# A change to a kernel

A Trainium2 kernel in Tile for eight cores. Each change is traced through the code before it is run; then its result is given, and at the end why.

## The inputs

From the reference program:

~~~python
kernel_name = 'mk_adj_ffn_d1_adj_r2_e09bed'
~~~

The reference program's inputs, by name, type and shape, before any split over the cores:

~~~text
x: bfloat16 [128, 128, 256]
adj: bfloat16 [128, 128]
L0_gnn_Wq: bfloat16 [256, 256]
L0_gnn_bq: bfloat16 [256]
L0_gnn_Wk: bfloat16 [256, 256]
L0_gnn_bk: bfloat16 [256]
L0_gnn_Wv: bfloat16 [256, 256]
L0_gnn_bv: bfloat16 [256]
L0_gnn_Wo: bfloat16 [256, 256]
L0_gnn_bo: bfloat16 [256]
L0_ffn_Wg: bfloat16 [256, 8]
L0_ffn_bg: bfloat16 [8]
L0_ffn_W1: bfloat16 [8, 256, 384]
L0_ffn_b1: bfloat16 [8, 384]
L0_ffn_W2: bfloat16 [8, 384, 256]
L0_ffn_b2: bfloat16 [8, 256]
~~~

## The kernel

This version passes the check below.

~~~python
import numpy as np
import concourse.bass as bass
from concourse import mybir
BF = mybir.dt.bfloat16
HF = mybir.dt.float16
F32 = mybir.dt.float32
I32 = mybir.dt.int32
U32 = mybir.dt.uint32
ALU = mybir.AluOpType
AF = mybir.ActivationFunctionType
AX = mybir.AxisListType
NB, D, NE, HID = 16, 256, 8, 384
SCALE = float(1.0 / np.sqrt(32.0))
DEN_SCALE = 2.0 ** -14
NSEG = 2
TPS = NB // NSEG
CAP = TPS * 128
BS = 256
NBLK = (2 * CAP - NE) // BS + NE
CAPS = CAP + BS
ROWS = NE * CAPS + BS
def input_shard_spec():
    return {"x": (("core_a", "core_b", "hbm"), None, None)}
def kernel(tc, ins, outs):
    import contextlib
    nc = tc.nc
    out = outs[0]
    g = lambda n: ins["L0_" + n]
    with contextlib.ExitStack() as st:
        st.enter_context(nc.allow_low_precision(reason="integer-valued indices and counts"))
        cst = st.enter_context(tc.sbuf_pool(name="cst", bufs=1))
        wk = st.enter_context(tc.sbuf_pool(name="wk", bufs=2))
        fk = st.enter_context(tc.sbuf_pool(name="fk", bufs=3))
        ast = st.enter_context(contextlib.ExitStack())
        pa = ast.enter_context(tc.psum_pool(name="pa", bufs=1))
        psc = pa.tile([128, 4, 2, 2, 128], F32, name="psc")
        pq = [pa.tile([128, 512], F32, name=f"pq{i}") for i in range(2)]
        pxp = pa.tile([128, 2, D], F32, name="pxp")
        ptt = pa.tile([128, 2, 512], HF, name="ptt")
        ptp = ptt[:, 0, :]
        pta = ptt[:, 1, :].rearrange("p (a n) -> p a n", a=2)
        prr = pq[1][:, 256:512]
        x_sb = cst.tile([128, NB, D], BF, name="x_sb")
        wq = cst.tile([128, 2, D], BF, name="wq")
        wkk = cst.tile([128, 2, D], BF, name="wkk")
        wv = cst.tile([128, 2, D], BF, name="wv")
        wo = cst.tile([128, 2, D], BF, name="wo")
        wg = cst.tile([128, 2, NE], BF, name="wg")
        w1 = cst.tile([128, NE * 2 * HID], BF, name="w1")
        w2 = cst.tile([128, NE * 3 * D], BF, name="w2")
        adj = cst.tile([128, 128], BF, name="adj")
        brow = cst.tile([8, 128], BF, name="brow")
        b1r = cst.tile([NE, HID], BF, name="b1r")
        bo_row = cst.tile([1, D], BF, name="bo_row")
        bg_row = cst.tile([128, NE], BF, name="bg_row")
        xr = ins["x"].rearrange("b t d -> t b d")
        nc.sync.dma_start(out=x_sb[:, 0:2, :], in_=xr[:, 0:2, :])
        nc.scalar.dma_start(out=wq[:], in_=g("gnn_Wq").rearrange("(c p) n -> p c n", p=128))
        nc.sync.dma_start(out=x_sb[:, 2:4, :], in_=xr[:, 2:4, :])
        nc.scalar.dma_start(out=wkk[:], in_=g("gnn_Wk").rearrange("(c p) n -> p c n", p=128))
        nc.sync.dma_start(out=brow[0:2, :], in_=g("gnn_bq").rearrange("(c p) -> c p", p=128))
        nc.sync.dma_start(out=brow[2:4, :], in_=g("gnn_bk").rearrange("(c p) -> c p", p=128))
        nc.sync.dma_start(out=brow[4:6, :], in_=g("gnn_bv").rearrange("(c p) -> c p", p=128))
        nc.scalar.dma_start(out=adj[:], in_=ins["adj"][:, :])
        nc.scalar.dma_start(out=wv[:], in_=g("gnn_Wv").rearrange("(c p) n -> p c n", p=128))
        nc.scalar.dma_start(out=wo[:], in_=g("gnn_Wo").rearrange("(c p) n -> p c n", p=128))
        nc.sync.dma_start(out=bo_row[:], in_=g("gnn_bo").rearrange("(o n) -> o n", o=1))
        nc.sync.dma_start(out=wg[:], in_=g("ffn_Wg").rearrange("(c p) n -> p c n", p=128))
        nc.gpsimd.dma_start(out=bg_row[:], in_=g("ffn_bg").rearrange("(o n) -> o n", o=1).to_broadcast([128, NE]))
        nc.sync.dma_start(out=x_sb[:, 4:8, :], in_=xr[:, 4:8, :])
        nc.sync.dma_start(out=b1r[:], in_=g("ffn_b1")[:, :])
        for k in range(2, 4):
            nc.sync.dma_start(out=x_sb[:, 4 * k:4 * k + 4, :], in_=xr[:, 4 * k:4 * k + 4, :])
        b2all = cst.tile([128, NE * D], BF, name="b2all")
        zt = cst.tile([128, 2 * D], HF, name="zt")
        nc.vector.memset(zt[:].bitcast(F32), 0.0)
        zin = zt[:].rearrange("p (a d) -> p a d", a=2)
        xg = [nc.dram_tensor(f"xg{s}", (ROWS, D), HF) for s in range(NSEG)]
        yg = [nc.dram_tensor(f"yg{s}", (NBLK * BS, D), HF) for s in range(NSEG)]
        def late_loads(dep):
            nc.gpsimd.tensor_copy(w1[:, 0:1], dep)
            nc.gpsimd.tensor_copy(w2[:, 0:1], dep)
            nc.gpsimd.tensor_copy(b2all[:, 0:1], dep)
            for s in range(NSEG):
                nc.sync.dma_start(out=xg[s][NE * CAPS:ROWS, :].rearrange("(p a) d -> p a d", a=2), in_=zin)
            nc.sync.dma_start(out=w1[:].rearrange("p (e c n) -> p e c n", e=NE, c=2), in_=g("ffn_W1").rearrange("e (c p) n -> p e c n", p=128))
            nc.sync.dma_start(out=w2[:].rearrange("p (e c n) -> p e c n", e=NE, c=3), in_=g("ffn_W2").rearrange("e (c p) n -> p e c n", p=128))
            nc.sync.dma_start(out=b2all[:], in_=g("ffn_b2").rearrange("(o e) n -> o (e n)", o=1).to_broadcast([128, NE * D]))
        idh = cst.tile([128, 128], HF, name="idh")
        idb = cst.tile([128, 128], BF, name="idb")
        nc.gpsimd.memset(idb[:], 1.0)
        nc.gpsimd.affine_select(out=idb[:], in_=idb[:], pattern=[[-1, 128]], compare_op=ALU.is_equal,
                                fill=0.0, base=0, channel_multiplier=1)
        nc.vector.tensor_copy(idh[:], idb[:])
        mhalf = cst.tile([128, 4], F32, name="mhalf")
        nc.gpsimd.memset(mhalf[:], -0.5)
        row1 = cst.tile([128, 128], HF, name="row1")
        nc.gpsimd.memset(row1[:], 0.0)
        nc.gpsimd.memset(row1[0:1, :], 1.0)
        bo_f = cst.tile([128, D], HF, name="bo_f")
        nc.gpsimd.memset(bo_f[:], 0.0)
        mb = cst.tile([128, 128], BF, name="mb")
        big = 1e9 / SCALE
        nc.vector.tensor_scalar(out=mb[:], in0=adj[:], scalar1=big, scalar2=-big, op0=ALU.mult, op1=ALU.add)
        ones_h = cst.tile([128, 128], HF, name="ones_h")
        nc.gpsimd.memset(ones_h[:], 1.0)
        tri = cst.tile([128, 128], HF, name="tri")
        nc.gpsimd.affine_select(out=tri[:], in_=ones_h[:], pattern=[[1, 128]], compare_op=ALU.is_gt,
                                fill=0.0, base=0, channel_multiplier=-1)
        iota_e = cst.tile([128, NE], F32, name="iota_e")
        iota_i = cst.tile([128, 64], I32, name="iota_i")
        nc.gpsimd.iota(iota_i[:, 0:NE], pattern=[[1, NE]], base=0, channel_multiplier=0)
        nc.vector.tensor_copy(iota_e[:], iota_i[:, 0:NE])
        iota_b = cst.tile([128, NBLK], F32, name="iota_b")
        nc.gpsimd.iota(iota_i[:, 8:8 + NBLK], pattern=[[1, NBLK]], base=0, channel_multiplier=0)
        nc.vector.tensor_copy(iota_b[:], iota_i[:, 8:8 + NBLK])
        iota_p = cst.tile([128, 1], F32, name="iota_p")
        nc.gpsimd.iota(iota_i[:, 40:41], pattern=[[1, 1]], base=0, channel_multiplier=1)
        nc.vector.tensor_copy(iota_p[:], iota_i[:, 40:41])
        ebase = cst.tile([128, NE], F32, name="ebase")
        nc.vector.tensor_scalar(out=ebase[:], in0=iota_e[:], scalar1=float(CAPS), scalar2=None, op0=ALU.mult)
        b256 = cst.tile([128, NBLK], F32, name="b256")
        nc.vector.tensor_scalar(out=b256[:], in0=iota_b[:], scalar1=float(BS), scalar2=None, op0=ALU.mult)
        i256 = cst.tile([128, CAP // BS], F32, name="i256")
        nc.vector.tensor_scalar(out=i256[:], in0=iota_b[:, 0:CAP // BS], scalar1=float(BS), scalar2=None, op0=ALU.mult)
        le8 = cst.tile([128, NE, NE], F32, name="le8")
        nc.vector.tensor_tensor(out=le8[:], in0=iota_e[:].unsqueeze(1).to_broadcast([128, NE, NE]),
                                in1=iota_e[:].unsqueeze(2).to_broadcast([128, NE, NE]), op=ALU.is_le)
        bT = cst.tile([128, 8], F32, name="bT")
        tb = ptp.bitcast(BF)
        nc.tensor.transpose(tb[:, 0:6], brow[0:6, :], idb[0:6, 0:6])
        nc.vector.tensor_copy(bT[:, 0:6], tb[:, 0:6])
        bvT = cst.tile([128, 2], BF, name="bvT")
        nc.vector.tensor_copy(bvT[:], tb[:, 4:6])
        pb = pq[0]
        for c in range(2):
            nc.tensor.matmul(pb[0:1, 0:D], bvT[:, c:c + 1], wo[:, c, :], start=(c == 0), stop=(c == 1))
        nc.vector.tensor_tensor(out=bo_f[0:1, :], in0=pb[0:1, 0:D], in1=bo_row[:], op=ALU.add)
        x1 = cst.tile([128, NB, D], F32, name="x1")
        oh = cst.tile([128, NB, 2, NE], HF, name="oh")
        posi = cst.tile([128, NB, 2], I32, name="posi")
        gidx = cst.tile([128, NB, 2], I32, name="gidx")
        gt = cst.tile([128, NB, 2], F32, name="gt")
        mxs = cst.tile([128, NB, 8], F32, name="mxs")
        xn = cst.tile([128, NB, D], HF, name="xn")
        v = cst.tile([128, 8, 8, 33], HF, name="v")
        nc.gpsimd.memset(v[:, :, :, 32:33], DEN_SCALE)
        def rstd(mv, n, nm):
            rs = wk.tile([128, n], F32, name="rs" + nm)
            ve = wk.tile([128, n], F32, name="ve" + nm)
            nc.vector.tensor_scalar(out=ve[:], in0=mv[:, :, 1], scalar1=1e-5, scalar2=None, op0=ALU.add)
            nc.gpsimd.tensor_tensor(out=rs[:], in0=ve[:], in1=mhalf[:, 0:n], op=ALU.pow)
            return rs
        mv1, rs1 = {}, {}
        def ln1_stats(n):
            q, j = n // 4, n % 4
            if j == 0:
                mv1[q] = wk.tile([128, 4, 2], F32, name="mva", bufs=3)
            stt = wk.tile([128, 6], F32, name="stta")
            nc.vector.bn_stats(out=stt[:], in_=x_sb[:, n, :])
            nc.vector.bn_aggr(out=mv1[q][:, j, :], in_=stt[:])
            if j == 3:
                rs1[q] = rstd(mv1[q], 4, "a")
        def ln1_apply(q):
            for j in range(4):
                nc.vector.tensor_scalar(out=xn[:, 4 * q + j, :], in0=x_sb[:, 4 * q + j, :], scalar1=mv1[q][:, j, 0:1],
                                        scalar2=rs1[q][:, j:j + 1], op0=ALU.subtract, op1=ALU.mult)
        qkv = {}
        def qkv_group(q, bk):
            xnT = wk.tile([128, 2, 512], HF, name="xnT")
            qT = wk.tile([128, 2, 512], HF, name="qT")
            kT = wk.tile([128, 2, 512], HF, name="kT")
            qkv[q] = (qT, kT)
            def tr(c):
                for j in range(4):
                    nc.tensor.transpose(ptp[:, 128 * j:128 * j + 128], xn[:, 4 * q + j, 128 * c:128 * c + 128], idh[:])
                nc.vector.tensor_copy(xnT[:, c, :], ptp)
            def proj_qk(w, dst, b0, c):
                po = bk[b0 + c]
                for k in range(2):
                    nc.tensor.matmul(po, w[:, k, 128 * c:128 * c + 128], xnT[:, k, :], start=(k == 0), stop=(k == 1))
                nc.scalar.activation(dst[:, c, :], po, AF.Identity, bias=bT[:, b0 + c:b0 + c + 1])
            def proj_v(jj):
                po = bk[4 + jj]
                for j in range(2):
                    for k in range(2):
                        nc.tensor.matmul(po[:, D * j:D * j + D], xnT[:, k, 128 * (2 * jj + j):128 * (2 * jj + j) + 128], wv[:, k, :],
                                         start=(k == 0), stop=(k == 1))
                vs = 4 * (q % 2) + 2 * jj
                nc.scalar.copy(v[:, vs:vs + 2, :, 0:32], po.rearrange("p (j h d) -> p j h d", j=2, h=8))
            return [lambda: tr(0), lambda: tr(1), lambda: proj_qk(wq, qT, 0, 0), lambda: proj_qk(wq, qT, 0, 1),
                    lambda: proj_qk(wkk, kT, 2, 0), lambda: proj_qk(wkk, kT, 2, 1), lambda: proj_v(0), lambda: proj_v(1)]
        Es = {}
        def scores(n):
            qT, kT = qkv[n // 4]
            t0, hb = 128 * (n % 4), n % 2
            for r in range(4):
                nc.tensor.matmul(psc[:, r, hb], mb[:], idb[:].unsqueeze(1).to_broadcast([128, 2, 128]),
                                 start=True, stop=False, skip_group_check=True)
            for c in range(2):
                for r in range(4):
                    nc.tensor.matmul(psc[:, r, hb, c, :], kT[32 * r:32 * r + 32, c, t0:t0 + 128],
                                     qT[32 * r:32 * r + 32, c, t0:t0 + 128], start=False,
                                     stop=(c == 1), skip_group_check=True)
            E_ = wk.tile([128, 4, 2, 128], BF, name="E_", bufs=3)
            nc.scalar.activation(E_[:], psc[:, :, hb], AF.Exp, scale=SCALE)
            Es[n] = E_
        ans = {}
        def attnv(n):
            E_ = Es.pop(n)
            hb = n % 2
            nm = psc[:, :, hb].rearrange("p r c n -> p r (c n)")[:, :, 0:66].rearrange("p r (c d) -> p r c d", c=2)
            for c in range(2):
                for r in range(4):
                    nc.tensor.matmul(nm[:, r, c, :], E_[:, r, c, :], v[:, n % 8, 4 * c + r, :], start=True, stop=True, skip_group_check=True)
            rec = wk.tile([128, 4, 2], F32, name="rec")
            nc.vector.reciprocal(rec[:], nm[:, :, :, 32])
            an = wk.tile([128, 2, 4, 32], HF, name="an", bufs=3)
            nc.vector.tensor_scalar(out=rec[:], in0=rec[:], scalar1=DEN_SCALE, scalar2=None, op0=ALU.mult)
            nc.vector.tensor_tensor(out=an[:].rearrange("p c r d -> p r c d"), in0=nm[:, :, :, 0:32],
                                    in1=rec[:].unsqueeze(3).to_broadcast([128, 4, 2, 32]), op=ALU.mult)
            ans[n] = an
        mv2s, xn2s, rss, aTs = {}, {}, {}, {}
        def proj_t(n):
            an = ans.pop(n)
            tp = pta[:, n % 2, :].rearrange("p (c n) -> p c n", c=2)
            for c in range(2):
                nc.tensor.transpose(tp[:, c, :], an[:, c].rearrange("p h d -> p (h d)"), idh[:])
            aT = wk.tile([128, 2, 128], HF, name="aT")
            nc.vector.tensor_copy(aT[:], tp)
            aTs[n] = aT
            xp = pxp[:, n % 2, :]
            nc.tensor.matmul(xp, idb[:], x_sb[:, n, :], start=True, stop=False, skip_group_check=True)
            nc.tensor.matmul(xp, row1[:], bo_f[:], start=False, stop=False, skip_group_check=True)
        def proj_o(n):
            aT = aTs.pop(n)
            xp = pxp[:, n % 2, :]
            for c in range(2):
                nc.tensor.matmul(xp, aT[:, c, :], wo[:, c, :], start=False, stop=(c == 1), skip_group_check=True)
            nc.scalar.copy(x1[:, n, :], xp)
        def ln2_stats(n):
            xp = pxp[:, n % 2, :]
            if n % 2 == 0:
                mv2s[n // 2] = wk.tile([128, 2, 2], F32, name="mvb")
            mv = mv2s[n // 2]
            stt = wk.tile([128, 6], F32, name="sttb")
            nc.vector.bn_stats(out=stt[:], in_=xp)
            nc.vector.bn_aggr(out=mv[:, n % 2, :], in_=stt[:])
            if n % 2 == 1:
                rss[n // 2] = rstd(mv, 2, "b")
        def ln2_apply(u):
            mv, rs = mv2s.pop(u), rss.pop(u)
            xn2 = wk.tile([128, 2, D], HF, name="xn2", bufs=5)
            for j in range(2):
                nc.vector.tensor_scalar(out=xn2[:, j, :], in0=x1[:, 2 * u + j, :], scalar1=mv[:, j, 0:1],
                                        scalar2=rs[:, j:j + 1], op0=ALU.subtract, op1=ALU.mult)
            xn2s[u] = xn2
        def route_t(u):
            xn2 = xn2s[u]
            tp = ptp.rearrange("p (c j n) -> p c j n", c=2, j=2)
            for c in range(2):
                for j in range(2):
                    nc.tensor.transpose(tp[:, c, j, :], xn2[:, j, 128 * c:128 * c + 128], idh[:])
            xn2T = wk.tile([128, 2, 256], HF, name="xn2T")
            nc.vector.tensor_copy(xn2T[:], tp.rearrange("p c j n -> p c (j n)"))
            xn2s[u, "T"] = xn2T
        def route_r(u):
            xn2T = xn2s.pop((u, "T"))
            rp = prr[:, 0:16].rearrange("p (j e) -> p j e", j=2)
            for j in range(2):
                for c in range(2):
                    nc.tensor.matmul(rp[:, j, :], xn2T[:, c, 128 * j:128 * j + 128], wg[:, c, :],
                                     start=(c == 0), stop=(c == 1), skip_group_check=True)
        acc_prev = [None]
        As = {}
        def route_top(u):
            t = 2 * u
            rp = prr[:, 0:16].rearrange("p (j e) -> p j e", j=2)
            s = wk.tile([128, 2, NE], F32, name="s")
            nc.vector.tensor_tensor(out=s[:], in0=rp, in1=bg_row[:].unsqueeze(1).to_broadcast([128, 2, NE]), op=ALU.add)
            ix = wk.tile([128, 2, 8], U32, name="ix")
            for j in range(2):
                nc.vector.max(out=mxs[:, t + j, :], in_=s[:, j, :])
            for j in range(2):
                nc.vector.max_index(out=ix[:, j, :], in_max=mxs[:, t + j, :], in_values=s[:, j, :])
            ixf = wk.tile([128, 2, 2], F32, name="ixf")
            nc.vector.tensor_copy(ixf[:], ix[:, :, 0:2])
            nc.vector.tensor_tensor(out=oh[:, t:t + 2], in0=iota_e[:].unsqueeze(1).unsqueeze(1).to_broadcast([128, 2, 2, NE]),
                                    in1=ixf[:].unsqueeze(3).to_broadcast([128, 2, 2, NE]), op=ALU.is_equal)
            A = wk.tile([128, 2, NE], HF, name="A")
            nc.vector.tensor_tensor(out=A[:], in0=oh[:, t:t + 2, 0, :], in1=oh[:, t:t + 2, 1, :], op=ALU.add)
            As[u] = A
        def route_rank(u):
            t = 2 * u
            A = As.pop(u)
            rk = prr[:, 16:32].rearrange("p (j e) -> p j e", j=2)
            first = t % TPS == 0
            for j in range(2):
                nc.tensor.matmul(rk[:, j, :], tri[:], A[:, j, :], start=True, stop=(first and j == 0), skip_group_check=True)
                if not first:
                    nc.tensor.matmul(rk[:, j, :], ones_h[:], acc_prev[0][:], start=False, stop=(j == 0), skip_group_check=True)
                if j == 1:
                    nc.tensor.matmul(rk[:, j, :], ones_h[:], A[:, 0, :], start=False, stop=True, skip_group_check=True)
            acc = wk.tile([128, NE], HF, name="acc", bufs=3)
            nc.gpsimd.tensor_tensor(out=acc[:], in0=A[:, 0, :], in1=A[:, 1, :], op=ALU.add)
            if not first:
                nc.gpsimd.tensor_tensor(out=acc[:], in0=acc[:], in1=acc_prev[0][:], op=ALU.add)
            acc_prev[0] = acc
        def route_pos(u):
            t = 2 * u
            rk = prr[:, 16:32].rearrange("p (j e) -> p j e", j=2)
            rkb = wk.tile([128, 2, NE], F32, name="rkb")
            nc.vector.tensor_tensor(out=rkb[:], in0=rk, in1=ebase[:].unsqueeze(1).to_broadcast([128, 2, NE]), op=ALU.add)
            tmp = wk.tile([128, 2, 2, NE], F32, name="tmp")
            nc.vector.tensor_tensor(out=tmp[:], in0=oh[:, t:t + 2], in1=rkb[:].unsqueeze(2).to_broadcast([128, 2, 2, NE]), op=ALU.mult)
            nc.vector.tensor_reduce(out=posi[:, t:t + 2, :], in_=tmp[:], axis=AX.X, op=ALU.add)
        def scatter(u, j):
            t = 2 * u
            seg = t // TPS
            for k in range(2):
                inst = nc.gpsimd.indirect_dma_start(
                    out=xg[seg][:, :], out_offset=bass.IndirectOffsetOnAxis(ap=posi[:, t + j, k:k + 1], axis=0),
                    in_=xn2s[u][:, j, :], in_offset=None)
                tc.declare_no_dep(inst.ins, group=f"sc{seg}", reason="scatters write distinct rows")
                tc.add_to_no_dep_group(f"sc{seg}", inst.ins)
        def gates(seg):
            a, b = seg * TPS, (seg + 1) * TPS
            d12 = wk.tile([128, TPS], F32, name="d12")
            nc.vector.tensor_tensor(out=d12[:], in0=mxs[:, a:b, 1], in1=mxs[:, a:b, 0], op=ALU.subtract)
            ge = wk.tile([128, TPS], F32, name="ge")
            nc.scalar.activation(ge[:], d12[:], AF.Exp)
            gp = wk.tile([128, TPS], F32, name="gp")
            nc.vector.tensor_scalar(out=gp[:], in0=ge[:], scalar1=1.0, scalar2=None, op0=ALU.add)
            nc.vector.reciprocal(gt[:, a:b, 0], gp[:])
            nc.vector.tensor_tensor(out=gt[:, a:b, 1], in0=gt[:, a:b, 0], in1=ge[:], op=ALU.mult)
        def table(seg, tabs):
            gates(seg)
            cp = prr[:, 32:40]
            nc.tensor.matmul(cp, ones_h[:], acc_prev[0][:], start=True, stop=True, skip_group_check=True)
            yield 1
            pofs = wk.tile([1, NE], I32, name="pofs")
            nc.vector.tensor_tensor(out=pofs[:], in0=cp[0:1], in1=ebase[0:1], op=ALU.add)
            _, pads = nc.values_load_multi_w_load_instructions(pofs[0:1, :], engines=[mybir.EngineType.SP], min_val=0, max_val=NE * CAPS)
            for e in range(NE):
                inst = nc.sync.dma_start(out=xg[seg][bass.ds(pads[e], BS), :].rearrange("(p a) d -> p a d", a=2), in_=zin)
                tc.declare_no_dep(inst.ins, group=f"sc{seg}", reason="pad rows lie past the scattered rows")
                tc.add_to_no_dep_group(f"sc{seg}", inst.ins)
            n256 = CAP // BS
            gtm = wk.tile([128, NE, n256], F32, name="gtm")
            nc.vector.tensor_tensor(out=gtm[:], in0=cp.unsqueeze(2).to_broadcast([128, NE, n256]),
                                    in1=i256[:].unsqueeze(1).to_broadcast([128, NE, n256]), op=ALU.is_gt)
            nbk = wk.tile([128, NE], F32, name="nbk")
            nc.vector.tensor_reduce(out=nbk[:], in_=gtm[:], axis=AX.X, op=ALU.add)
            lm = wk.tile([128, NE, NE], F32, name="lm")
            nc.vector.tensor_tensor(out=lm[:], in0=le8[:], in1=nbk[:].unsqueeze(1).to_broadcast([128, NE, NE]), op=ALU.mult)
            ends = wk.tile([128, NE], F32, name="ends")
            nc.vector.tensor_reduce(out=ends[:], in_=lm[:], axis=AX.X, op=ALU.add)
            geb = wk.tile([128, NBLK, NE], F32, name="geb")
            nc.vector.tensor_tensor(out=geb[:], in0=iota_b[:].unsqueeze(2).to_broadcast([128, NBLK, NE]),
                                    in1=ends[:].unsqueeze(1).to_broadcast([128, NBLK, NE]), op=ALU.is_ge)
            ebk = wk.tile([128, NBLK], F32, name="ebk")
            nc.vector.tensor_reduce(out=ebk[:], in_=geb[:], axis=AX.X, op=ALU.add)
            voff = wk.tile([128, NE], F32, name="voff")
            nc.vector.tensor_scalar(out=voff[:], in0=nbk[:], scalar1=-float(BS), scalar2=float(CAPS), op0=ALU.mult, op1=ALU.add)
            nc.vector.tensor_tensor(out=geb[:], in0=geb[:], in1=voff[:].unsqueeze(1).to_broadcast([128, NBLK, NE]), op=ALU.mult)
            off = wk.tile([128, NBLK], F32, name="off")
            nc.vector.tensor_reduce(out=off[:], in_=geb[:], axis=AX.X, op=ALU.add)
            nc.vector.tensor_tensor(out=off[:], in0=off[:], in1=b256[:], op=ALU.add)
            tbl = wk.tile([1, 3, NBLK], I32, name="tbl")
            nc.vector.tensor_scalar(out=tbl[:, 0, :], in0=off[0:1, :], scalar1=float(NE * CAPS), scalar2=None, op0=ALU.min)
            nc.vector.tensor_scalar(out=tbl[:, 1, :], in0=ebk[0:1, :], scalar1=float(NE - 1), scalar2=768.0, op0=ALU.min, op1=ALU.mult)
            nc.vector.tensor_scalar(out=tbl[:, 2, :], in0=ebk[0:1, :], scalar1=float(NE - 1), scalar2=float(D), op0=ALU.min, op1=ALU.mult)
            ohb = wk.tile([NE, NBLK], BF, name="ohb")
            nc.vector.tensor_scalar(out=ohb[:], in0=ebk[0:NE, :], scalar1=iota_p[0:NE, :], scalar2=None, op0=ALU.is_equal)
            yield 1
            bps = prr[:, 48:48 + 3 * NBLK].rearrange("p (c b) -> p c b", c=3)
            for c in range(3):
                nc.tensor.matmul(bps[:, c, :], b1r[:, 128 * c:128 * c + 128], ohb[:], start=True, stop=True, skip_group_check=True)
            yield 1
            bias = wk.tile([128, 3, NBLK], F32, name="bias")
            nc.vector.tensor_copy(bias[:], bps)
            dl = wk.tile([128, NE], F32, name="dl")
            nc.vector.tensor_tensor(out=dl[:], in0=ends[:], in1=nbk[:], op=ALU.subtract)
            nc.vector.scalar_tensor_tensor(out=dl[:], in0=dl[:], scalar=float(BS), in1=ebase[:], op0=ALU.mult, op1=ALU.subtract)
            a, b = seg * TPS, (seg + 1) * TPS
            dm = wk.tile([128, TPS, 2, NE], F32, name="dm")
            nc.vector.tensor_tensor(out=dm[:], in0=oh[:, a:b], in1=dl[:].unsqueeze(1).unsqueeze(1).to_broadcast([128, TPS, 2, NE]), op=ALU.mult)
            dr = wk.tile([128, TPS, 2], F32, name="dr")
            nc.vector.tensor_reduce(out=dr[:], in_=dm[:], axis=AX.X, op=ALU.add)
            nc.vector.tensor_tensor(out=gidx[:, a:b, :], in0=dr[:], in1=posi[:, a:b, :], op=ALU.add)
            _, offs = nc.values_load_multi_w_load_instructions(tbl[0:1, 0, :], engines=[mybir.EngineType.SP], min_val=0, max_val=NE * CAPS)
            tabs.append((offs, tbl, bias))
        def table_regs(offs, tbl, bias):
            _, wofs = nc.values_load_multi_w_load_instructions(tbl[0:1, 1, :], engines=[mybir.EngineType.PE], min_val=0, max_val=(NE - 1) * 768)
            _, eids = nc.values_load_multi_w_load_instructions(tbl[0:1, 2, :], engines=[mybir.EngineType.DVE], min_val=0, max_val=(NE - 1) * D)
            return offs, wofs, eids, bias
        def block(seg, b, offs, wofs, eids, bias):
            xb = fk.tile([128, 2, D], HF, name="xb", bufs=5)
            nc.sync.dma_start(out=xb[:], in_=xg[seg][bass.ds(offs[b], BS), :].rearrange("(j p) d -> p j d", p=128))
            tp = pf.tile([128, 2, 2, 128], HF, name="tpb")
            for c in range(2):
                for j in range(2):
                    nc.tensor.transpose(tp[:, c, j, :], xb[:, j, 128 * c:128 * c + 128], idh[:])
            xT = fk.tile([128, 2, 256], HF, name="xT")
            nc.vector.tensor_copy(xT[:], tp[:].rearrange("p c j n -> p c (j n)"))
            hT = fk.tile([128, 3, 256], HF, name="hT")
            ps = pf.tile([128, 4, 256], F32, name="ps1")
            for c in range(3):
                for k in range(2):
                    nc.tensor.matmul(ps[:, c, :], w1[:, bass.ds(wofs[b] + (k * HID + 128 * c), 128)], xT[:, k, :],
                                     start=(k == 0), stop=(k == 1))
                nc.scalar.activation(hT[:, c, :], ps[:, c, :], AF.Gelu, bias=bias[:, c, b:b + 1])
            yp = pf.tile([128, 2, D], F32, name="yp")
            for j in range(2):
                for c in range(3):
                    nc.tensor.matmul(yp[:, j, :], hT[:, c, 128 * j:128 * j + 128], w2[:, bass.ds(wofs[b] + c * D, D)],
                                     start=(c == 0), stop=(c == 2))
            yb = fk.tile([128, 2, D], HF, name="yb")
            nc.vector.tensor_tensor(out=yb[:], in0=yp[:], in1=b2all[:, bass.ds(eids[b], D)].unsqueeze(1).to_broadcast([128, 2, D]), op=ALU.add)
            nc.sync.dma_start(out=yg[seg][BS * b:BS * b + BS, :].rearrange("(j p) d -> p j d", p=128), in_=yb[:])
        def combine(q):
            seg = 4 * q // TPS
            ob = fk.tile([128, 4, D], BF, name="ob", bufs=4)
            for j in range(4):
                t = 4 * q + j
                ys = []
                for k in range(2):
                    y = fk.tile([128, D], HF, name=f"y{k}")
                    nc.gpsimd.indirect_dma_start(out=y[:], out_offset=None, in_=yg[seg][:, :],
                                                 in_offset=bass.IndirectOffsetOnAxis(ap=gidx[:, t, k:k + 1], axis=0))
                    ys.append(y)
                nc.vector.scalar_tensor_tensor(out=x1[:, t, :], in0=ys[0][:], scalar=gt[:, t, 0:1], in1=x1[:, t, :],
                                               op0=ALU.mult, op1=ALU.add)
                nc.vector.scalar_tensor_tensor(out=ob[:, j, :], in0=ys[1][:], scalar=gt[:, t, 1:2], in1=x1[:, t, :],
                                               op0=ALU.mult, op1=ALU.add)
            dst = cst.tile([128, 8, 4, D], BF, name=f"ev{q}")
            with tc.collective(replica_groups=[list(range(8))], shared_outs=[dst[:]], sems=1) as cc:
                (recv,) = cc.sems
                cc.remote_dma_broadcast_einops(dst[:], ob[:], remote_sem=recv, repeat="R p j f -> S p R j f")
                cc.wait_inc(recv, 16, acquire=[dst[:]])
            for r in range(8):
                eng = nc.sync if r % 2 == 0 else nc.scalar
                eng.dma_start(out=out[16 * r + 4 * q:16 * r + 4 * q + 4].rearrange("b t d -> t b d"), in_=dst[:, r])
        for i in range(14):
            nc.tensor.matmul(pq[1][:], zt[:, 0:128], zt[:], start=True, stop=True)
        for n in range(4):
            ln1_stats(n)
        ln1_apply(0)
        ms = st.enter_context(contextlib.ExitStack())
        ms.enter_context(tc.manual_schedule(engines={mybir.EngineType.PE, mybir.EngineType.Activation, mybir.EngineType.DVE, mybir.EngineType.Pool}))
        banks0 = [psc[:, r].rearrange("p b c n -> p (b c n)") for r in range(4)] + [pq[0][:], pxp[:].rearrange("p a n -> p (a n)")]
        for i, f in enumerate(qkv_group(0, banks0)):
            f()
            if i == 2:
                late_loads(qkv[0][0][:, 0, 0:1])
            if 2 <= i < 6:
                ln1_stats(i + 2)
        scores(0)
        ln1_apply(1)
        tabs = []
        pend = []
        gens = []
        NU = NB // 2
        for n in range(NB + 7):
            m = n - 1
            odd = n % 2 == 1
            if n % 4 == 0 and n // 4 + 1 < 4:
                if n // 4 + 1 >= 2:
                    ln1_apply(n // 4 + 1)
                pend = qkv_group(n // 4 + 1, [pq[0][:]] * 6)
            if 0 <= m < NB:
                proj_t(m)
            for ge in list(gens):
                if next(ge, 0) == 0:
                    gens.remove(ge)
            if odd:
                u = (n - 7) // 2
                if 0 <= u < NU:
                    route_pos(u)
                    scatter(u, 0)
                    scatter(u, 1)
                    if (2 * u + 2) % TPS == 0:
                        gens.append(table(u // (TPS // 2), tabs))
                u = (n - 3) // 2
                if 0 <= u < NU:
                    ln2_apply(u)
            else:
                u = (n - 4) // 2
                if 0 <= u < NU:
                    route_t(u)
                u = (n - 6) // 2
                if 0 <= u < NU:
                    route_rank(u)
            if n < NB:
                attnv(n)
            if pend:
                pend.pop(0)()
            if 0 <= m < NB:
                proj_o(m)
                ln2_stats(m)
            if n + 1 < NB:
                scores(n + 1)
            if n + 8 < NB:
                ln1_stats(n + 8)
            if pend:
                pend.pop(0)()
            if odd:
                u = (n - 5) // 2
                if 0 <= u < NU:
                    route_top(u)
            else:
                u = (n - 4) // 2
                if 0 <= u < NU:
                    route_r(u)
        while gens:
            for ge in list(gens):
                if next(ge, 0) == 0:
                    gens.remove(ge)
        ms.close()
        ast.close()
        pf = st.enter_context(tc.psum_pool(name="pf", bufs=2, reuse_waits="tile"))
        tabs[0] = table_regs(*tabs[0])
        for b in range(NBLK):
            if b == 6:
                tabs[1] = table_regs(*tabs[1])
            block(0, b, *tabs[0])
        for q in range(2):
            combine(q)
        for b in range(NBLK):
            block(1, b, *tabs[1])
        for q in range(2, 4):
            combine(q)
~~~

## The check

Each version is built for the chip and then run in the instruction-level simulator with its race detector on. The run must end, and the outputs must be finite and agree with the reference within bounds. A version can fail by a data race, a semaphore race, a deadlock, NaN or inf, wrong values, a read of memory that it has not written, or a refusal by the build. The simulator fills memory that was never written with NaN and refuses most reads of bytes that still belong to an earlier tile. Tile gives a tile its slot at its first write; tiles of one tag take their slots in the order in which the code first writes them, while other ready work may be reordered; a deadlock over slots is found when the kernel is built.

## Change 1, to the kernel above

~~~diff
--- before.py
+++ after.py
@@ -33,13 +33,12 @@
         fk = st.enter_context(tc.sbuf_pool(name="fk", bufs=3))
         ast = st.enter_context(contextlib.ExitStack())
         pa = ast.enter_context(tc.psum_pool(name="pa", bufs=1))
-        psc = pa.tile([128, 4, 2, 2, 128], F32, name="psc")
-        pq = [pa.tile([128, 512], F32, name=f"pq{i}") for i in range(2)]
+        psc = [pa.tile([128, 2, 2, 128], F32, name=f"psc{r}") for r in range(4)]
+        pq = pa.tile([128, 512], F32, name="pq")
+        pn = pa.tile([128, 512], F32, name="pn")
         pxp = pa.tile([128, 2, D], F32, name="pxp")
-        ptt = pa.tile([128, 2, 512], HF, name="ptt")
-        ptp = ptt[:, 0, :]
-        pta = ptt[:, 1, :].rearrange("p (a n) -> p a n", a=2)
-        prr = pq[1][:, 256:512]
+        ptp = pa.tile([128, 512], HF, name="ptp")
+        prr = pn[:, 320:512]
         x_sb = cst.tile([128, NB, D], BF, name="x_sb")
         wq = cst.tile([128, 2, D], BF, name="wq")
         wkk = cst.tile([128, 2, D], BF, name="wkk")
@@ -127,12 +126,12 @@
         nc.vector.tensor_tensor(out=le8[:], in0=iota_e[:].unsqueeze(1).to_broadcast([128, NE, NE]),
                                 in1=iota_e[:].unsqueeze(2).to_broadcast([128, NE, NE]), op=ALU.is_le)
         bT = cst.tile([128, 8], F32, name="bT")
-        tb = ptp.bitcast(BF)
+        tb = ptp[:].bitcast(BF)
         nc.tensor.transpose(tb[:, 0:6], brow[0:6, :], idb[0:6, 0:6])
         nc.vector.tensor_copy(bT[:, 0:6], tb[:, 0:6])
         bvT = cst.tile([128, 2], BF, name="bvT")
         nc.vector.tensor_copy(bvT[:], tb[:, 4:6])
-        pb = pq[0]
+        pb = pq
         for c in range(2):
             nc.tensor.matmul(pb[0:1, 0:D], bvT[:, c:c + 1], wo[:, c, :], start=(c == 0), stop=(c == 1))
         nc.vector.tensor_tensor(out=bo_f[0:1, :], in0=pb[0:1, 0:D], in1=bo_row[:], op=ALU.add)
@@ -152,29 +151,41 @@
             nc.gpsimd.tensor_tensor(out=rs[:], in0=ve[:], in1=mhalf[:, 0:n], op=ALU.pow)
             return rs
         mv1, rs1 = {}, {}
+        def run(*gs):
+            gs = list(gs)
+            while gs:
+                for x in list(gs):
+                    if next(x, 0) == 0:
+                        gs.remove(x)
+        def seq(*gs):
+            for x in gs:
+                yield from x
         def ln1_stats(n):
             q, j = n // 4, n % 4
             if j == 0:
                 mv1[q] = wk.tile([128, 4, 2], F32, name="mva", bufs=3)
-            stt = wk.tile([128, 6], F32, name="stta")
+            stt = wk.tile([128, 6], F32, name="stta", bufs=4)
             nc.vector.bn_stats(out=stt[:], in_=x_sb[:, n, :])
+            yield 1
             nc.vector.bn_aggr(out=mv1[q][:, j, :], in_=stt[:])
-            if j == 3:
-                rs1[q] = rstd(mv1[q], 4, "a")
+        def ln1_fin(q):
+            rs1[q] = rstd(mv1[q], 4, "a")
         def ln1_apply(q):
             for j in range(4):
                 nc.vector.tensor_scalar(out=xn[:, 4 * q + j, :], in0=x_sb[:, 4 * q + j, :], scalar1=mv1[q][:, j, 0:1],
                                         scalar2=rs1[q][:, j:j + 1], op0=ALU.subtract, op1=ALU.mult)
+                yield 1
         qkv = {}
-        def qkv_group(q, bk):
+        def qkv_group(q, bk=None):
             xnT = wk.tile([128, 2, 512], HF, name="xnT")
             qT = wk.tile([128, 2, 512], HF, name="qT")
             kT = wk.tile([128, 2, 512], HF, name="kT")
             qkv[q] = (qT, kT)
+            bk = bk or [pq[:]] * 6
             def tr(c):
                 for j in range(4):
                     nc.tensor.transpose(ptp[:, 128 * j:128 * j + 128], xn[:, 4 * q + j, 128 * c:128 * c + 128], idh[:])
-                nc.vector.tensor_copy(xnT[:, c, :], ptp)
+                nc.vector.tensor_copy(xnT[:, c, :], ptp[:])
             def proj_qk(w, dst, b0, c):
                 po = bk[b0 + c]
                 for k in range(2):
@@ -191,63 +202,69 @@
             return [lambda: tr(0), lambda: tr(1), lambda: proj_qk(wq, qT, 0, 0), lambda: proj_qk(wq, qT, 0, 1),
                     lambda: proj_qk(wkk, kT, 2, 0), lambda: proj_qk(wkk, kT, 2, 1), lambda: proj_v(0), lambda: proj_v(1)]
         Es = {}
-        def scores(n):
-            qT, kT = qkv[n // 4]
-            t0, hb = 128 * (n % 4), n % 2
+        def scores(u):
+            qT, kT = qkv[u // 2]
+            o = 256 * (u % 2)
             for r in range(4):
-                nc.tensor.matmul(psc[:, r, hb], mb[:], idb[:].unsqueeze(1).to_broadcast([128, 2, 128]),
+                nc.tensor.matmul(psc[r][:], mb[:], idb[:].unsqueeze(1).to_broadcast([128, 4, 128]),
                                  start=True, stop=False, skip_group_check=True)
+            E_ = wk.tile([128, 4, 2, 2, 128], BF, name="E_")
+            for b in range(2):
+                t0 = o + 128 * b
+                for c in range(2):
+                    for r in range(4):
+                        nc.tensor.matmul(psc[r][:, b, c, :], kT[32 * r:32 * r + 32, c, t0:t0 + 128],
+                                         qT[32 * r:32 * r + 32, c, t0:t0 + 128], start=False,
+                                         stop=(b == 1 and c == 1), skip_group_check=True)
+            for r in range(4):
+                nc.scalar.activation(E_[:, r], psc[r][:], AF.Exp, scale=SCALE)
+            Es[u] = E_
+        ans = {}
+        nm = pn[:, 0:264].rearrange("p (h d) -> p h d", h=8)
+        def attnv_mm(u, b):
+            E_ = Es[u]
             for c in range(2):
                 for r in range(4):
-                    nc.tensor.matmul(psc[:, r, hb, c, :], kT[32 * r:32 * r + 32, c, t0:t0 + 128],
-                                     qT[32 * r:32 * r + 32, c, t0:t0 + 128], start=False,
-                                     stop=(c == 1), skip_group_check=True)
-            E_ = wk.tile([128, 4, 2, 128], BF, name="E_", bufs=3)
-            nc.scalar.activation(E_[:], psc[:, :, hb], AF.Exp, scale=SCALE)
-            Es[n] = E_
-        ans = {}
-        def attnv(n):
-            E_ = Es.pop(n)
-            hb = n % 2
-            nm = psc[:, :, hb].rearrange("p r c n -> p r (c n)")[:, :, 0:66].rearrange("p r (c d) -> p r c d", c=2)
-            for c in range(2):
-                for r in range(4):
-                    nc.tensor.matmul(nm[:, r, c, :], E_[:, r, c, :], v[:, n % 8, 4 * c + r, :], start=True, stop=True, skip_group_check=True)
-            rec = wk.tile([128, 4, 2], F32, name="rec")
-            nc.vector.reciprocal(rec[:], nm[:, :, :, 32])
-            an = wk.tile([128, 2, 4, 32], HF, name="an", bufs=3)
-            nc.vector.tensor_scalar(out=rec[:], in0=rec[:], scalar1=DEN_SCALE, scalar2=None, op0=ALU.mult)
-            nc.vector.tensor_tensor(out=an[:].rearrange("p c r d -> p r c d"), in0=nm[:, :, :, 0:32],
-                                    in1=rec[:].unsqueeze(3).to_broadcast([128, 4, 2, 32]), op=ALU.mult)
-            ans[n] = an
+                    h = 4 * c + r
+                    nc.tensor.matmul(nm[:, h, :], E_[:, r, b, c, :], v[:, (2 * u + b) % 8, h, :], start=True, stop=True)
+        def attnv_n(u, b):
+            if b == 0:
+                ans[u] = wk.tile([128, 2, 8, 32], HF, name="an")
+            rec = wk.tile([128, 8], F32, name="rec")
+            nc.vector.reciprocal(rec[:], nm[:, :, 32])
+            nc.vector.scalar_tensor_tensor(out=ans[u][:, b], in0=nm[:, :, 0:32], scalar=DEN_SCALE,
+                                           in1=rec[:].unsqueeze(2).to_broadcast([128, 8, 32]), op0=ALU.mult, op1=ALU.mult)
         mv2s, xn2s, rss, aTs = {}, {}, {}, {}
-        def proj_t(n):
-            an = ans.pop(n)
-            tp = pta[:, n % 2, :].rearrange("p (c n) -> p c n", c=2)
-            for c in range(2):
-                nc.tensor.transpose(tp[:, c, :], an[:, c].rearrange("p h d -> p (h d)"), idh[:])
-            aT = wk.tile([128, 2, 128], HF, name="aT")
-            nc.vector.tensor_copy(aT[:], tp)
-            aTs[n] = aT
-            xp = pxp[:, n % 2, :]
-            nc.tensor.matmul(xp, idb[:], x_sb[:, n, :], start=True, stop=False, skip_group_check=True)
-            nc.tensor.matmul(xp, row1[:], bo_f[:], start=False, stop=False, skip_group_check=True)
-        def proj_o(n):
-            aT = aTs.pop(n)
-            xp = pxp[:, n % 2, :]
-            for c in range(2):
-                nc.tensor.matmul(xp, aT[:, c, :], wo[:, c, :], start=False, stop=(c == 1), skip_group_check=True)
-            nc.scalar.copy(x1[:, n, :], xp)
-        def ln2_stats(n):
-            xp = pxp[:, n % 2, :]
-            if n % 2 == 0:
-                mv2s[n // 2] = wk.tile([128, 2, 2], F32, name="mvb")
-            mv = mv2s[n // 2]
-            stt = wk.tile([128, 6], F32, name="sttb")
-            nc.vector.bn_stats(out=stt[:], in_=xp)
-            nc.vector.bn_aggr(out=mv[:, n % 2, :], in_=stt[:])
-            if n % 2 == 1:
-                rss[n // 2] = rstd(mv, 2, "b")
+        tpj = ptp[:].rearrange("p (j c n) -> p j c n", j=2, c=2)
+        def proj_t(u):
+            an = ans[u]
+            for j in range(2):
+                for c in range(2):
+                    nc.tensor.transpose(tpj[:, j, c, :], an[:, j, 4 * c:4 * c + 4, :].rearrange("p h d -> p (h d)"), idh[:])
+        def proj_e(u):
+            aT = wk.tile([128, 2, 2, 128], HF, name="aT")
+            nc.vector.tensor_copy(aT[:], tpj)
+            aTs[u] = aT
+        def proj_x(u):
+            nc.tensor.matmul(pxp[:], idb[:], x_sb[:, 2 * u:2 * u + 2, :], start=True, stop=False, skip_group_check=True)
+            nc.tensor.matmul(pxp[:], row1[:], bo_f[:].unsqueeze(1).to_broadcast([128, 2, D]), start=False, stop=False, skip_group_check=True)
+        def proj_o(u):
+            aT = aTs.pop(u)
+            for j in range(2):
+                for c in range(2):
+                    nc.tensor.matmul(pxp[:, j, :], aT[:, j, c, :], wo[:, c, :], start=False, stop=(j == 1 and c == 1), skip_group_check=True)
+            nc.scalar.copy(x1[:, 2 * u:2 * u + 2, :], pxp[:])
+        def ln2_stats(u):
+            mv = wk.tile([128, 2, 2], F32, name="mvb")
+            mv2s[u] = mv
+            stt = wk.tile([128, 2, 6], F32, name="sttb")
+            for j in range(2):
+                nc.vector.bn_stats(out=stt[:, j, :], in_=pxp[:, j, :])
+                yield 1
+            for j in range(2):
+                nc.vector.bn_aggr(out=mv[:, j, :], in_=stt[:, j, :])
+                yield 1
+            rss[u] = rstd(mv, 2, "b")
         def ln2_apply(u):
             mv, rs = mv2s.pop(u), rss.pop(u)
             xn2 = wk.tile([128, 2, D], HF, name="xn2", bufs=5)
@@ -257,16 +274,17 @@
             xn2s[u] = xn2
         def route_t(u):
             xn2 = xn2s[u]
-            tp = ptp.rearrange("p (c j n) -> p c j n", c=2, j=2)
+            tp = ptp[:].rearrange("p (c j n) -> p c j n", c=2, j=2)
             for c in range(2):
                 for j in range(2):
                     nc.tensor.transpose(tp[:, c, j, :], xn2[:, j, 128 * c:128 * c + 128], idh[:])
+        def route_e(u):
             xn2T = wk.tile([128, 2, 256], HF, name="xn2T")
-            nc.vector.tensor_copy(xn2T[:], tp.rearrange("p c j n -> p c (j n)"))
+            nc.vector.tensor_copy(xn2T[:], ptp[:].rearrange("p (c n) -> p c n", c=2))
             xn2s[u, "T"] = xn2T
         def route_r(u):
             xn2T = xn2s.pop((u, "T"))
-            rp = prr[:, 0:16].rearrange("p (j e) -> p j e", j=2)
+            rp = pxp[:, 0, 0:16].rearrange("p (j e) -> p j e", j=2)
             for j in range(2):
                 for c in range(2):
                     nc.tensor.matmul(rp[:, j, :], xn2T[:, c, 128 * j:128 * j + 128], wg[:, c, :],
@@ -275,25 +293,30 @@
         As = {}
         def route_top(u):
             t = 2 * u
-            rp = prr[:, 0:16].rearrange("p (j e) -> p j e", j=2)
+            rp = pxp[:, 0, 0:16].rearrange("p (j e) -> p j e", j=2)
             s = wk.tile([128, 2, NE], F32, name="s")
             nc.vector.tensor_tensor(out=s[:], in0=rp, in1=bg_row[:].unsqueeze(1).to_broadcast([128, 2, NE]), op=ALU.add)
+            yield 1
             ix = wk.tile([128, 2, 8], U32, name="ix")
             for j in range(2):
                 nc.vector.max(out=mxs[:, t + j, :], in_=s[:, j, :])
+            yield 1
             for j in range(2):
                 nc.vector.max_index(out=ix[:, j, :], in_max=mxs[:, t + j, :], in_values=s[:, j, :])
+            yield 1
             ixf = wk.tile([128, 2, 2], F32, name="ixf")
             nc.vector.tensor_copy(ixf[:], ix[:, :, 0:2])
+            yield 1
             nc.vector.tensor_tensor(out=oh[:, t:t + 2], in0=iota_e[:].unsqueeze(1).unsqueeze(1).to_broadcast([128, 2, 2, NE]),
                                     in1=ixf[:].unsqueeze(3).to_broadcast([128, 2, 2, NE]), op=ALU.is_equal)
+            yield 1
             A = wk.tile([128, 2, NE], HF, name="A")
             nc.vector.tensor_tensor(out=A[:], in0=oh[:, t:t + 2, 0, :], in1=oh[:, t:t + 2, 1, :], op=ALU.add)
             As[u] = A
         def route_rank(u):
             t = 2 * u
             A = As.pop(u)
-            rk = prr[:, 16:32].rearrange("p (j e) -> p j e", j=2)
+            rk = prr[:, 0:16].rearrange("p (j e) -> p j e", j=2)
             first = t % TPS == 0
             for j in range(2):
                 nc.tensor.matmul(rk[:, j, :], tri[:], A[:, j, :], start=True, stop=(first and j == 0), skip_group_check=True)
@@ -308,11 +331,13 @@
             acc_prev[0] = acc
         def route_pos(u):
             t = 2 * u
-            rk = prr[:, 16:32].rearrange("p (j e) -> p j e", j=2)
+            rk = prr[:, 0:16].rearrange("p (j e) -> p j e", j=2)
             rkb = wk.tile([128, 2, NE], F32, name="rkb")
             nc.vector.tensor_tensor(out=rkb[:], in0=rk, in1=ebase[:].unsqueeze(1).to_broadcast([128, 2, NE]), op=ALU.add)
+            yield 1
             tmp = wk.tile([128, 2, 2, NE], F32, name="tmp")
             nc.vector.tensor_tensor(out=tmp[:], in0=oh[:, t:t + 2], in1=rkb[:].unsqueeze(2).to_broadcast([128, 2, 2, NE]), op=ALU.mult)
+            yield 1
             nc.vector.tensor_reduce(out=posi[:, t:t + 2, :], in_=tmp[:], axis=AX.X, op=ALU.add)
         def scatter(u, j):
             t = 2 * u
@@ -337,7 +362,6 @@
             gates(seg)
             cp = prr[:, 32:40]
             nc.tensor.matmul(cp, ones_h[:], acc_prev[0][:], start=True, stop=True, skip_group_check=True)
-            yield 1
             pofs = wk.tile([1, NE], I32, name="pofs")
             nc.vector.tensor_tensor(out=pofs[:], in0=cp[0:1], in1=ebase[0:1], op=ALU.add)
             _, pads = nc.values_load_multi_w_load_instructions(pofs[0:1, :], engines=[mybir.EngineType.SP], min_val=0, max_val=NE * CAPS)
@@ -442,80 +466,96 @@
                 eng = nc.sync if r % 2 == 0 else nc.scalar
                 eng.dma_start(out=out[16 * r + 4 * q:16 * r + 4 * q + 4].rearrange("b t d -> t b d"), in_=dst[:, r])
         for i in range(14):
-            nc.tensor.matmul(pq[1][:], zt[:, 0:128], zt[:], start=True, stop=True)
-        for n in range(4):
-            ln1_stats(n)
-        ln1_apply(0)
+            nc.tensor.matmul(pq[:], zt[:, 0:128], zt[:], start=True, stop=True)
+        run(*[ln1_stats(n) for n in range(4)])
+        ln1_fin(0)
+        run(ln1_apply(0))
         ms = st.enter_context(contextlib.ExitStack())
         ms.enter_context(tc.manual_schedule(engines={mybir.EngineType.PE, mybir.EngineType.Activation, mybir.EngineType.DVE, mybir.EngineType.Pool}))
-        banks0 = [psc[:, r].rearrange("p b c n -> p (b c n)") for r in range(4)] + [pq[0][:], pxp[:].rearrange("p a n -> p (a n)")]
-        for i, f in enumerate(qkv_group(0, banks0)):
+        bank = lambda t: t[:].rearrange("p b c n -> p (b c n)")
+        g0 = qkv_group(0, [pq[:], pn[:], pxp[:].rearrange("p a n -> p (a n)"), bank(psc[3]), pq[:], pn[:]])
+        for i, f in enumerate(g0[:6]):
             f()
             if i == 2:
                 late_loads(qkv[0][0][:, 0, 0:1])
-            if 2 <= i < 6:
-                ln1_stats(i + 2)
         scores(0)
-        ln1_apply(1)
-        tabs = []
-        pend = []
-        gens = []
+        for f in g0[6:]:
+            f()
+        run(*[ln1_stats(n) for n in range(4, 8)])
+        ln1_fin(1)
+        run(*[ln1_stats(n) for n in range(8, 12)])
+        run(ln1_apply(1))
+        ln1_fin(2)
+        mkqkv = lambda gq: qkv_group(gq, [pq[:], pn[:], pq[:], pq[:], pn[:], pq[:]]) if gq < NB // 4 else [lambda: None] * 8
+        pcn = mkqkv(1)
+        for f in pcn[:3]:
+            f()
+        tabs, gens = [], []
         NU = NB // 2
-        for n in range(NB + 7):
-            m = n - 1
-            odd = n % 2 == 1
-            if n % 4 == 0 and n // 4 + 1 < 4:
-                if n // 4 + 1 >= 2:
-                    ln1_apply(n // 4 + 1)
-                pend = qkv_group(n // 4 + 1, [pq[0][:]] * 6)
-            if 0 <= m < NB:
-                proj_t(m)
-            for ge in list(gens):
+        pc = []
+        nop = lambda: None
+        def step(lst):
+            for ge in list(lst):
                 if next(ge, 0) == 0:
-                    gens.remove(ge)
-            if odd:
-                u = (n - 7) // 2
-                if 0 <= u < NU:
-                    route_pos(u)
-                    scatter(u, 0)
-                    scatter(u, 1)
-                    if (2 * u + 2) % TPS == 0:
-                        gens.append(table(u // (TPS // 2), tabs))
-                u = (n - 3) // 2
-                if 0 <= u < NU:
-                    ln2_apply(u)
-            else:
-                u = (n - 4) // 2
-                if 0 <= u < NU:
-                    route_t(u)
-                u = (n - 6) // 2
-                if 0 <= u < NU:
-                    route_rank(u)
-            if n < NB:
-                attnv(n)
-            if pend:
-                pend.pop(0)()
-            if 0 <= m < NB:
-                proj_o(m)
-                ln2_stats(m)
-            if n + 1 < NB:
-                scores(n + 1)
-            if n + 8 < NB:
-                ln1_stats(n + 8)
-            if pend:
-                pend.pop(0)()
-            if odd:
-                u = (n - 5) // 2
-                if 0 <= u < NU:
-                    route_top(u)
-            else:
-                u = (n - 4) // 2
-                if 0 <= u < NU:
-                    route_r(u)
+                    lst.remove(ge)
+        none = lambda: iter(())
+        for u in range(NU + 3):
+            gq = u // 2 + 1
+            even = u % 2 == 0
+            if not even:
+                pc, pcn = pcn, mkqkv(gq + 1)
+            live = lambda w: 0 <= w < NU
+            if live(u):
+                attnv_mm(u, 0)
+            if live(u - 1):
+                proj_t(u - 1)
+            if live(u):
+                attnv_n(u, 0)
+            if live(u - 1):
+                proj_e(u - 1)
+            if live(u + 1):
+                scores(u + 1)
+            if live(u - 2):
+                ln2_apply(u - 2)
+            if not even:
+                pcn[0]()
+            if live(u):
+                attnv_mm(u, 1)
+                attnv_n(u, 1)
+            if live(u - 1):
+                proj_x(u - 1)
+            if not even:
+                pcn[1]()
+            if live(u - 1):
+                proj_o(u - 1)
+            if live(u - 3):
+                route_rank(u - 3)
+            if live(u - 2):
+                route_t(u - 2)
+            run(route_pos(u - 3) if live(u - 3) else none(), ln2_stats(u - 1) if live(u - 1) else none())
+            if live(u - 2):
+                route_e(u - 2)
+            if live(u - 3):
+                scatter(u - 3, 0)
+                scatter(u - 3, 1)
+            (pcn[3] if even else pc[6])()
+            if live(u - 2):
+                route_r(u - 2)
+            (pcn[4] if even else pc[7])()
+            fill = none()
+            if not even and gq + 2 < NB // 4:
+                fill = seq(*[ln1_stats(4 * (gq + 2) + i) for i in range(4)])
+            elif even and gq + 1 < NB // 4:
+                fill = ln1_apply(gq + 1)
+            run(route_top(u - 2) if live(u - 2) else none(), fill)
+            if not even and gq + 2 < NB // 4:
+                ln1_fin(gq + 2)
+            (pcn[5] if even else pcn[2])()
+            if live(u - 3) and (2 * (u - 3) + 2) % TPS == 0:
+                gens.append(table((u - 3) // (TPS // 2), tabs))
+            step(gens)
         while gens:
-            for ge in list(gens):
-                if next(ge, 0) == 0:
-                    gens.remove(ge)
+            step(gens)
         ms.close()
         ast.close()
         pf = st.enter_context(tc.psum_pool(name="pf", bufs=2, reuse_waits="tile"))
~~~

### Trace

1. Hunks in order.
 - PSUM: `psc` becomes four one-bank tiles; `pq` is one bank; new `pn`; `ptp` is its own tile; `prr = pn[:, 320:512]`.
 - Setup uses `ptp[:]` and `pq`.
 - `run`/`seq` are added; `ln1_stats`, `ln1_apply` become generators; `ln1_fin` is split off; `stta` gets 4 bufs.
 - `scores`, `attnv_mm`/`attnv_n`, `proj_*` and `ln2_stats` work on pairs of tiles; `E_`, `an` fall to 2 larger bufs.
 - `route_e` is split off; router logits move to `pxp`; rank moves to `prr[:, 0:16]`.
 - `table` loses its first yield.
 - The main loop is rewritten over `u` in 0..10.

2. PSUM space. `psc{r}`: 2·2·128·4 = 2048 B, four banks; `pq`, `pn` 2048 B each; `pxp` 2·256·4 = 2048 B; `ptp` 1024 B padded to a bank. That is eight of eight. `NBLK` = 2040//256 + 8 = 15, so `bps` ends at `prr` column 93 of 192, and `nm` ends at 264 < 320. Everything fits, and `ast.close()` still precedes `pf`.

3. SBUF space. Growth: `E_` 6144→8192, `an` 1536→2048, `aT` 1024→2048, small tiles about 128, near 3.7 KB. With 32-byte rounding: `cst` about 142480 (including 65536 for four `ev`), `wk` 37824, `fk` 27136, total 207440 B. The Trainium skill gives about 208 KiB usable. The margin of about 5,400 B suffices.

4. Scores. The mask matmul opens `psc[r][:]` over 512 columns with `start=True`, then four `start=False` matmuls add into 128-column pieces. No second `start` clears bits before the end. Could row tiles collide in a bank? Row tile `r` writes only `psc[r]`, so each row tile has its own bank. The mask's moving operand is `[128, 4, 128]` against output `[128, 2, 2, 128]`: 512 elements each. Whether the builder compares shapes strictly is not printed; element counts and hardware limits agree.

5. Attention values. `nm[:, h, :]` is written by single start/stop matmuls, so clearing bits loses no sum. `E_[:, r, b, c, :]` and head `h = 4 * c + r` match `kT[32 * r..., c]`. `attnv_n` has one PSUM input `nm` and SBUF `rec`, legal for VectorE. Its value is numerator·2^-14/(sum·2^-14), as before. `an[:, j, 4 * c:4 * c + 4, :]` gives the same 128 features per `c` as before.

6. Does `E_` with 2 bufs stall? At trip `u`, `scores(u + 1)` takes the slot of `E_(u-1)`, whose last reader `attnv_mm(u-1, 1)` was in trip `u-1`. `an(u)` reuses `an(u-2)`, read by `proj_t(u-2)` in trip `u-1`. Leaving `Es` unpopped is harmless, since a release depends on the accessors. No wait points forward.

7. QKV pipeline by hand.
 - Before the loop, group 0 is complete and group 1 has run items 0–2, after `run(ln1_apply(1))`.
 - u=0: `pcn[3]`, `pcn[4]`, `pcn[5]` finish q/k of group 1; fill applies `xn` for group 2, whose `rs1[2]` exists by `ln1_fin(2)`.
 - u=1: `pc` is group 1, `pcn` group 2; `scores(2)` reads complete q/k; `pc[6]`, `pc[7]` write v slots 4–7, first read at u=2. Stats 12–15 and `ln1_fin(3)` run.
 - u=2: group 2 q/k finish; fill applies group 3.
 - u=3: v slots 0–3 get group 2, while `attnv_mm(3)` reads slots 6, 7; u=4 reads 0, 1.
 - u=5: group 3 fills slots 4–7, while trip 5 reads slots 2, 3; u=6 reads 4, 5. `mkqkv(4)` is eight no-ops; later indexing of `pc[7]` is valid.
 `qT` of group 2 overwrites group 0 at the end of u=1, after `scores(1)` at u=0. `mv1[3]` and `rs1[3]` reuse slots whose applies were issued earlier. Every read has its writer.

8. `ptp` sharing. Order per trip: `proj_t`, `proj_e`, on odd trips `tr(0)` and copy, `tr(1)` and copy, then `route_t`, `route_e`. Each fill is evacuated before the next is issued. `proj_t` layout (j c n) equals `tpj`; `route_t` layout (c j n) equals `route_e`'s `"p (c n)"` with n=256. Contents match.

9. `pxp` sharing. `proj_x` opens all 512 columns; the bias row and `proj_o` add. ScalarE copies it to `x1` and `ln2_stats` reads it before `route_r` writes columns 0:16 with a new start. `route_top` reads those in the same trip, before the next `proj_x`. In `route_r`, `j` is the outer loop, so j=1's start clears bits only after j=0 is summed. Tracking on this one tile orders the engines.

10. `pn` sharing: can a projection overwrite rank or table data? `route_rank` is followed by `route_pos` before `pcn[3]` or `pc[6]` writes `pn`. The rank sum is contiguous on PE, each j closing before another start. `cp` is now read inside the step that writes it, `pofs` and `gtm` included, so the lost yield removes only distance.
 Segment 0's table starts at u=6; `bps` is written at u=7 and read at u=8. In between come `route_rank(5)` in columns 320:336 and no-op projections; `attnv_mm(8)` is not live. The Trainium skill says `first_mm` clears bits, not bytes, so columns 368:413 survive. Segment 1 starts at u=10 and drains in `while gens`.

11. Routing lifetimes. At u, `ln2_apply(u-2)` finds `x1` and `rss` from trip u-1. `mvb(u-1)` replaces `mvb(u-3)`, consumed at u-1. `A(u-2)` replaces `A(u-4)`, read at u-1. `acc_prev` at u=6 belongs to pair 3, the end of segment 0, and is used by `table` before `route_rank(4)`. Pool's order (acc adds, pow, scatter) depends only on earlier work.

12. Fixed-order cycles. PE's `attnv_mm(u, 1)` waits for `attnv_n(u, 0)`, earlier on DVE; `tr(0)` waits for `proj_e`; `route_r` waits for `route_e` and `ln2_stats`; `proj_o` waits for `proj_e`. All waits point backward in program order, so manual scheduling yields no cycle. `late_loads` still reads `qT` after its writing activation at i == 2.

13. Weighing. The riskiest new access is `bps` living in `pn` across trip 8; it closes with `[lambda: None] * 8` for absent groups and `live(u)` false at 8. The residual doubt is the 4D/3D mask matmul shape at build. No printed line gives a fault; a pass is expected.

Verdict before the run: it passes the check (chance of passing: 82 in 100).

### Result

The version passed the check.

## Why change 1 passed

A near version read memory that it had not written, or went out of bounds:

~~~text
concourse.bass_interp.WorkerFailure: Worker process crashed during simulation: 1 (exit code 1), 2 (exit code 1), 3 (exit code 1), 4 (exit code 1), 5 (exit code 1), 6 (exit code 1), 7 (exit code 1), 8 (exit code 1)
Worker 1 raised RuntimeError: Attempt to read data for sbuf tensor kT_328 (id: 67) accessed memory that's uninitialized
(The other workers' errors are in this exception's `raised`, and on stderr.)
~~~

From that version to this one:

~~~diff
--- before.py
+++ after.py
@@ -484,5 +484,11 @@
         run(*[ln1_stats(n) for n in range(4, 8)])
         ln1_fin(1)
+        run(*[ln1_stats(n) for n in range(8, 12)])
         run(ln1_apply(1))
+        ln1_fin(2)
+        mkqkv = lambda gq: qkv_group(gq, [pq[:], pn[:], pq[:], pq[:], pn[:], pq[:]]) if gq < NB // 4 else [lambda: None] * 8
+        pcn = mkqkv(1)
+        for f in pcn[:3]:
+            f()
         tabs, gens = [], []
         NU = NB // 2
@@ -497,6 +503,6 @@
             gq = u // 2 + 1
             even = u % 2 == 0
-            if even:
-                pc = qkv_group(gq, [pq[:], pn[:], pq[:], pq[:], pn[:], pq[:]]) if gq < NB // 4 else [nop] * 8
+            if not even:
+                pc, pcn = pcn, mkqkv(gq + 1)
             live = lambda w: 0 <= w < NU
             if live(u):
@@ -512,6 +518,6 @@
             if live(u - 2):
                 ln2_apply(u - 2)
-            if even:
-                pc[0]()
+            if not even:
+                pcn[0]()
             if live(u):
                 attnv_mm(u, 1)
@@ -519,6 +525,6 @@
             if live(u - 1):
                 proj_x(u - 1)
-            if even:
-                pc[1]()
+            if not even:
+                pcn[1]()
             if live(u - 1):
                 proj_o(u - 1)
@@ -533,15 +539,17 @@
                 scatter(u - 3, 0)
                 scatter(u - 3, 1)
-            pc[2 if even else 5]()
+            (pcn[3] if even else pc[6])()
             if live(u - 2):
                 route_r(u - 2)
-            pc[3 if even else 6]()
+            (pcn[4] if even else pc[7])()
             fill = none()
-            if gq + 1 < NB // 4:
-                fill = seq(*[ln1_stats(4 * (gq + 1) + i) for i in range(4)]) if even else ln1_apply(gq + 1)
+            if not even and gq + 2 < NB // 4:
+                fill = seq(*[ln1_stats(4 * (gq + 2) + i) for i in range(4)])
+            elif even and gq + 1 < NB // 4:
+                fill = ln1_apply(gq + 1)
             run(route_top(u - 2) if live(u - 2) else none(), fill)
-            if even and gq + 1 < NB // 4:
-                ln1_fin(gq + 1)
-            pc[4 if even else 7]()
+            if not even and gq + 2 < NB // 4:
+                ln1_fin(gq + 2)
+            (pcn[5] if even else pcn[2])()
             if live(u - 3) and (2 * (u - 3) + 2) % TPS == 0:
                 gens.append(table((u - 3) // (TPS // 2), tabs))
~~~

The place most easily broken is the distance between the `kT` projections of a group and `scores(u + 1)`, which reads `qkv[(u + 1) // 2]`. At odd `u` that index moves to the next group, and the call stands early in the trip.

In the passing version all four q/k items of the next group are issued by the end of the preceding even trip. Item 2 runs before the loop or at the end of an odd trip, through `(pcn[5] if even else pcn[2])()`. Items 3, 4 and 5 run in the even trip. At u=1, `scores(2)` therefore reads a complete `kT` of group 1.

The near version created the group in the even trip and ran items 0 to 4 there. Item 5, `proj_qk(wkk, kT, 2, 1)`, waited for `pc[2 if even else 5]()` in the odd trip, after `scores(u + 1)`. The `c == 1` half of `kT` was thus read unwritten at u=1. That fits "sbuf tensor kT_328 ... uninitialized"; `qT` was already complete from items 2 and 3. The message does not name the reading instruction, but only the matmuls in `scores` read `kT`.

The rule comes from the message and the check: a read must follow a write of those bytes. `pc, pcn = pcn, mkqkv(gq + 1)` starts each group one odd trip earlier, which makes room for item 5.

On a chip. No chip run of this version is shown, and a pass in the simulator leaves that open.

The trace in hindsight. Step 7 decided it: it ran the groups by hand and found "u=0: `pcn[3]`, `pcn[4]`, `pcn[5]` finish q/k of group 1" before "`scores(2)` reads complete q/k". Its v slots recount correctly: group 2 writes 0–3 at u=3, read from u=4.

Step 10's "no-op projections" stands: between the write of `bps` at the end of u=7 and its read at the end of u=8, the only QKV projection calls are items 3, 4 and 5 of `mkqkv(5)`, a list of no-ops.

The SBUF total in step 3 was not itemised and is 16 bytes short: with each tile rounded up to 32 bytes, the printed shapes give 142496 B for `cst`, 207456 B in all and a margin of about 5,400 B. The successful build settles that it fits. The build also settles the mask matmul's shape doubt from steps 4 and 13.

Step 13 named `bps` as riskiest, whereas the near version broke at `kT`.

To carry over. When a software-pipelined loop spreads one group's projections over trips, list the trip and position of every item against the first consumer of that group, the last half-tile included.
